# Three-layer compressed interaction network over gathered embeddings with dense head

A Trainium2 kernel in raw Bass, and a series of changes to it. Each change is traced through the code, then its result is given.

The kernel handles 1024 samples in eight tiles of 128, each cut into four groups of 32 and chunks of 8. Pool gathers one row per sample from each of 40 tables into `rows`, and the PE and ACT turn them into `e` and `eT` through PSUM banks. DVE forms products of field pairs, ACT and DVE split them into high and low parts, the PE sums them in `pX1`, and the second layer runs through the five `Y` banks, whose results DVE, ACT and Pool weight and add into `x2`. `pG` serves `G` and the third layer's partial sums, and the dense head runs partly beside the last tile in `pP` and then in the `Y` banks. Semaphore counts order the engines, some of them with an opening credit added at the start.

## The inputs

The reference program's inputs, by name, type and shape:

~~~text
dense_ctx: float32 [1024, 16]
ids: int32 [1024, 40]
tbl_0: float32 [12500, 16]
tbl_1: float32 [1000, 16]
tbl_2: float32 [1250, 16]
tbl_3: float32 [1000, 16]
tbl_4: float32 [12500, 16]
tbl_5: float32 [12500, 16]
tbl_6: float32 [12500, 16]
tbl_7: float32 [1000, 16]
tbl_8: float32 [1000, 16]
tbl_9: float32 [12500, 16]
tbl_10: float32 [1250, 16]
tbl_11: float32 [1250, 16]
tbl_12: float32 [1000, 16]
tbl_13: float32 [1000, 16]
tbl_14: float32 [1000, 16]
tbl_15: float32 [125000, 16]
tbl_16: float32 [125000, 16]
tbl_17: float32 [1000, 16]
tbl_18: float32 [1250, 16]
tbl_19: float32 [1000, 16]
tbl_20: float32 [1000, 16]
tbl_21: float32 [125000, 16]
tbl_22: float32 [125000, 16]
tbl_23: float32 [1250, 16]
tbl_24: float32 [12500, 16]
tbl_25: float32 [1000, 16]
tbl_26: float32 [1000, 16]
tbl_27: float32 [12500, 16]
tbl_28: float32 [12500, 16]
tbl_29: float32 [1250, 16]
tbl_30: float32 [1250, 16]
tbl_31: float32 [12500, 16]
tbl_32: float32 [1250, 16]
tbl_33: float32 [12500, 16]
tbl_34: float32 [125000, 16]
tbl_35: float32 [1250, 16]
tbl_36: float32 [12500, 16]
tbl_37: float32 [125000, 16]
tbl_38: float32 [125000, 16]
tbl_39: float32 [125000, 16]
W_top1: float32 [400, 512]
b_top1: float32 [512]
W_top2: float32 [512, 256]
b_top2: float32 [256]
W_top3: float32 [256, 1]
L0_rec_k0: float32 [128, 40, 40]
L0_rec_k1: float32 [128, 128, 40]
L0_rec_k2: float32 [128, 128, 40]
~~~

## The kernel

This version passes the check below.

~~~python
from contextlib import ExitStack
import numpy as np
import concourse.bass as bass
from concourse import mybir
B, M, D, H = 1024, 40, 16, 128
TILE_B, GROUP_B, CHUNK_B = 128, 32, 8
TILES = B // TILE_B
GROUPS = TILE_B // GROUP_B
CHUNKS = GROUP_B // CHUNK_B
TILE_CHUNKS = GROUPS * CHUNKS
NG = GROUP_B * D
NC = CHUNK_B * D
BANK_M = 512 // H
STEPS = M // BANK_M
GSTEPS = STEPS * CHUNKS
DVE_STEPS = (0, 3, 5, 8)
ACT_STEPS = (1, 2, 4, 6, 7, 9)
NDVE, NACT = len(DVE_STEPS), len(ACT_STEPS)
SUMMED = NACT - 1
STTS = NDVE * BANK_M
ADDS = SUMMED - 1
RING = 5
REP = 3
PR = REP * M
BLOCKS = (M // 2 + 1) // REP
SLOTS = 4
GM = M + 1
TABLES = M
PARTIALS = BANK_M + 2 + BANK_M
PIECE = 256
PIECES = ((0, 256), (256, 512), (512, 768), (768, 896), (896, 1024))
OUTPUTS = 7
BESIDE = OUTPUTS * (len(PIECES) - 1)
CREDIT_STT = 2 * BANK_M
CREDIT_ACT = 2
CREDIT_ADD = 3
CREDIT_ONE = 1
def build(nc, ids, tables, ident_in, mask_in, k0a_in, k0b_in, k1_in, k2_in, w1_in, w1d_in,
          b1_in, w2_in, b2_in, w3_in, dense_in, out):
    f32, f32r, i32 = mybir.dt.float32, mybir.dt.float32r, mybir.dt.int32
    ALU, ACT, AX = mybir.AluOpType, mybir.ActivationFunctionType, mybir.AxisListType
    ctx = ExitStack()
    with ctx:
        def sb(name, shape, dt=f32):
            return ctx.enter_context(nc.sbuf_tensor(name, shape, dt))
        def sem(name):
            return ctx.enter_context(nc.semaphore(name))
        idx = sb("idx", [TILE_B, M], i32)
        rows = sb("rows", [TILE_B, M, D])
        ident = sb("ident", [128, 128])
        mask = sb("mask", [128, CHUNK_B])
        w0H = sb("w0H", [PR, BLOCKS, H], f32r)
        w0L = sb("w0L", [PR, BLOCKS, H], f32r)
        k1H = sb("k1H", [H, M * H], f32r)
        k1L = sb("k1L", [H, M * H], f32r)
        k2 = sb("k2", [H, M, H])
        b1 = sb("b1", [128, 4])
        b2 = sb("b2", [128, 2])
        w1 = sb("w1", [128, 3, 512])
        w2 = sb("w2", [128, 4, 256])
        w3 = sb("w3", [128, 2])
        packed = sb("packed", [128, TILE_B * D])
        e = packed[0:M, :].rearrange("m (b d) -> m b d", d=D)
        dense = packed[64:64 + D, 0:B]
        w1d = packed[64:64 + D, B:B + 512]
        y = packed[96:97, 0:B]
        eT = sb("eT", [128, TILE_CHUNKS, M])
        eTg = sb("eTg", [128, 2, CHUNKS, M])
        eRep = sb("eRep", [PR, NG])
        prod = sb("prod", [PR, SLOTS, NG])
        prodH = sb("prodH", [PR, 2, NG], f32r)
        prodL = sb("prodL", [PR, 2, NG], f32r)
        xH = sb("xH", [H, NG], f32r)
        xL = sb("xL", [H, NG], f32r)
        scaled = sb("scaled", [128, 4, BANK_M * H])
        part = sb("part", [128, 2, PARTIALS, H])
        x2 = sb("x2", [128, 2, H])
        eBlk = sb("eBlk", [128, 2, CHUNKS, CHUNK_B, GM])
        G = sb("G", [H, 2, GM, TILE_B])
        z1 = sb("z1", [H, B])
        z2 = sb("z2", [H, B])
        z3 = sb("z3", [H, B])
        z3p = sb("z3p", [H, 3, TILE_B])
        h1 = sb("h1", [128, 4, PIECE])
        h2 = sb("h2", [128, 2, PIECE])
        Gflat = G[:, :, :, :].rearrange("p a m b -> p (a m b)")
        k1raw = Gflat[:, 0:M * H]
        w0a = Gflat[0:PR, M * H:M * H + BLOCKS * H]
        w0b = Gflat[0:PR, M * H + BLOCKS * H:M * H + 2 * BLOCKS * H]
        def bank(name):
            return ctx.enter_context(nc.psum_tensor(name, [128, 512], f32))
        Y = [bank(f"Y{i}") for i in range(RING)]
        pP = bank("pP")
        pX1, pG = bank("pX1"), bank("pG")
        FIRST_PREP = (Y[0], Y[1], Y[2], Y[3], Y[4], pP)
        e2 = nc.dram_tensor("e2", (2 * M, B * D), f32, kind="Internal").ap()
        idx_in, consts_in, w0_in, k1_loaded, tail_in = map(
            sem, ("idx_in", "consts_in", "w0_in", "k1_loaded", "tail_in"))
        gathered = sem("gathered")
        gather_near = sem("gather_near")
        w0_sum = sem("w0_sum")
        w0_high = sem("w0_high")
        k_ready = sem("k_ready")
        prep_ps = sem("prep_ps")
        e_copied = sem("e_copied")
        e_first = sem("e_first")
        e_stored = sem("e_stored")
        eT_ready = sem("eT_ready")
        rep_in = sem("rep_in")
        shift_in = [sem("shift_in01"), sem("shift_in23")]
        prod_ready = sem("prod_ready")
        prodH_ready = sem("prodH_ready")
        prodL_ready = sem("prodL_ready")
        prod_used = sem("prod_used")
        xH_ready = sem("xH_ready")
        xL_ready = sem("xL_ready")
        y_dve = sem("y_dve")
        y_act = sem("y_act")
        stt_done = sem("stt_done")
        act_done = sem("act_done")
        add_done = sem("add_done")
        x2_ready = sem("x2_ready")
        eTg_in = [sem("eTg_in0"), sem("eTg_in1")]
        eBlk_in = [sem("eBlk_in0"), sem("eBlk_in1")]
        g_ps = sem("g_ps")
        g_copied = sem("g_copied")
        z3_ps = sem("z3_ps")
        z3_copied = sem("z3_copied")
        z3_ready = sem("z3_ready")
        z2_ready = sem("z2_ready")
        blk_clear = sem("blk_clear")
        mlp_ps = sem("mlp_ps")
        mlp_act = sem("mlp_act")
        stored = sem("stored")
        block = ctx.enter_context(nc.Block())
        PRODUCT_AT = [3 + 7 * j // 2 for j in range(BLOCKS)]
        HIGH, LOW, ADD = 2, 3, 8
        PREP_AT = (5, 9, 13, 17, 22, 27)
        Z3_AT = ((0, 24), (0, 34), (1, 4))
        Z3_M = (0, 13, 26, M)
        DENSE_AT = [2 + 56 * n // 10 for n in range(BESIDE)]
        def dense_bank(n):
            return pP if n < BESIDE else Y[n % RING]
        def wait_bank_free(pe, S, s):
            c, i = divmod(s - RING, STEPS)
            C = S * CHUNKS + c
            if i in DVE_STEPS:
                pe.wait_ge(stt_done, BANK_M * (NDVE * C + DVE_STEPS.index(i) + 1) + CREDIT_STT)
            else:
                pe.wait_ge(act_done, NACT * C + ACT_STEPS.index(i) + 1 + CREDIT_ACT)
        def group_count(T, g):
            return T * (GROUPS // 2) + g // 2 + 1
        def in_steps(bank_work, others):
            for s in range(GSTEPS):
                for at, what in others:
                    if at == s:
                        what()
                bank_work(s)
            for at, what in others:
                if at >= GSTEPS:
                    what()
        def all_tiles(eng, tile):
            tile(0, True, False)
            with eng.Fori(1, TILES - 1) as t:
                tile(t, False, False)
            tile(TILES - 1, False, True)
        @block.sync
        def _(sp):
            sp.dma_start(idx[:, :], ids[0:TILE_B, :]).then_inc(idx_in, 16)
            sp.dma_start(ident[:, :], ident_in).then_inc(consts_in, 16)
            sp.dma_start(mask[:, :], mask_in).then_inc(consts_in, 16)
            sp.dma_start(w0a, k0a_in).then_inc(w0_in, 16)
            sp.dma_start(w0b, k0b_in).then_inc(w0_in, 16)
            sp.dma_start(k1raw, k1_in).then_inc(k1_loaded, 16)
            sp.dma_start(k2[:, :, :], k2_in).then_inc(tail_in, 16)
            sp.dma_start(b1[:, :], b1_in).then_inc(tail_in, 16)
            sp.dma_start(b2[:, :], b2_in).then_inc(tail_in, 16)
            sp.dma_start(w3[:, :], w3_in).then_inc(tail_in, 16)
            def store_e(T):
                sp.wait_ge(e_copied, 4 * (T + 1))
                for b0, b1_, done in ((0, GROUP_B, e_first), (GROUP_B, TILE_B, e_stored)):
                    n = (b1_ - b0) * D
                    src = e[:, b0:b1_, :].rearrange("m b d -> m (b d)")
                    dst = e2[:, bass.ds(T * TILE_B * D + b0 * D, n)]
                    for i in range(2):
                        sp.dma_start(dst[i * M:(i + 1) * M, :], src).then_inc(done, 16)
            def from_e2(S, row, *pattern):
                base = e2[row:row + 1, bass.ds(S * NG, NG)]
                return bass.AP(base.tensor, base.offset,
                               [(rows_ * B * D, n) for rows_, n in pattern] + [(1, NG)])
            def shifted(S, j0, n):
                for j in range(j0, j0 + n):
                    sp.dma_start(prod[:, j % SLOTS, :], from_e2(S, REP * j, (1, REP), (1, M))
                                 ).then_inc(shift_in[j0 % SLOTS // 2], 16)
            def first_blocks(S):
                later = not (isinstance(S, int) and S == 0)
                if later:
                    sp.wait_ge(prod_ready, BLOCKS * S)
                sp.dma_start(eRep[:, :], from_e2(S, 0, (0, REP), (1, M))).then_inc(rep_in, 16)
                if later:
                    sp.wait_ge(prodL_ready, BLOCKS * S - 1)
                shifted(S, 0, 2)
                if later:
                    sp.wait_ge(prodL_ready, BLOCKS * S)
                shifted(S, 2, 2)
            def last_blocks(S):
                sp.wait_ge(prodL_ready, BLOCKS * S + 2)
                shifted(S, 4, 2)
                sp.wait_ge(prodL_ready, BLOCKS * S + 3)
                shifted(S, 6, 1)
            def next_indices(T):
                sp.wait_ge(prep_ps, 6 * (T - 1) + 4)
                sp.dma_start(idx[:, :], ids[bass.ds(T * TILE_B, TILE_B), :]).then_inc(idx_in, 16)
            def scalars_of(T, g):
                S = T * GROUPS + g
                if g == 0:
                    sp.wait_ge(eT_ready, 2 * (T + 1))
                if not (isinstance(T, int) and S < 2):
                    sp.wait_ge(stt_done, STTS * CHUNKS * (S - 1) + CREDIT_STT)
                    sp.wait_ge(act_done, NACT * CHUNKS * (S - 1) + CREDIT_ACT)
                    sp.wait_ge(g_ps, CHUNKS * (S - 1) + CREDIT_ONE)
                src = eT[:, g * CHUNKS:(g + 1) * CHUNKS, :]
                sp.dma_start(eTg[:, g % 2, :, :], src).then_inc(eTg_in[g % 2], 16)
                for b in range(CHUNK_B):
                    n = slice(b * D, (b + 1) * D)
                    sp.dma_start(eBlk[n, g % 2, :, b, 0:M],
                                 eT[n, g * CHUNKS:(g + 1) * CHUNKS, :]).then_inc(eBlk_in[g % 2], 16)
            def group(T, g, nxt, after, store, indices):
                S = T * GROUPS + g
                if nxt:
                    last_blocks(S + 1)
                    scalars_of(T + (g + 1) // GROUPS, (g + 1) % GROUPS)
                if store:
                    store_e(T + 1)
                    sp.wait_ge(e_first, 32 * (T + 2))
                    sp.wait_ge(e_stored, 32 * (T + 2))
                if indices:
                    next_indices(T + 2)
                if after:
                    first_blocks(S + 2)
            def tile(T, prepare, indices, last):
                for g in range(GROUPS):
                    group(T, g, not (last and g == GROUPS - 1), not (last and g >= GROUPS - 2),
                          g == 2 and prepare, g == 2 and indices)
            next_indices(1)
            store_e(0)
            sp.wait_ge(e_first, 32)
            first_blocks(0)
            last_blocks(0)
            sp.wait_ge(blk_clear, 3)
            scalars_of(0, 0)
            sp.dma_start(w1[:, :, :], w1_in).then_inc(tail_in, 16)
            sp.dma_start(w1d[:, :], w1d_in).then_inc(tail_in, 16)
            sp.dma_start(w2[:, :, :], w2_in).then_inc(tail_in, 16)
            sp.dma_start(dense[:, :], dense_in).then_inc(tail_in, 16)
            sp.wait_ge(e_stored, 32)
            first_blocks(1)
            tile(0, True, True, False)
            with sp.Fori(1, TILES - 2) as T:
                tile(T, True, True, False)
            tile(TILES - 2, True, False, False)
            tile(TILES - 1, False, False, True)
            sp.wait_ge(tail_in, 128)
            sp.wait_ge(mlp_act, OUTPUTS * len(PIECES))
            sp.dma_start(out.rearrange("b one -> one b"), y[:, :]).then_inc(stored, 16)
            sp.wait_ge(stored, 16)
        @block.gpsimd
        def _(pool):
            pool.sem_inc(add_done, CREDIT_ADD)
            def gather(f):
                pool.indirect_dma_start(rows[:, f, :], None, tables[f],
                                        bass.IndirectOffsetOnAxis(idx[:, f:f + 1], 0)
                                        ).then_inc(gathered, 16)
            pool.wait_ge(idx_in, 16)
            for f in range(TABLES):
                gather(f)
            pool.sem_inc(gather_near, 1)
            pool.memset(eBlk[:, :, :, :, :], 0.0).then_inc(blk_clear, 1)
            pool.wait_ge(blk_clear, 1)
            pool.wait_ge(consts_in, 32)
            for slot in range(2):
                pool.tensor_copy(eBlk[:, slot, :, :, M],
                                 mask[:, None, :].to_broadcast([128, CHUNKS, CHUNK_B])
                                 ).then_inc(blk_clear, 1)
            early, late = 10, 8
            ahead = [3] * (TILE_CHUNKS - early)
            behind = [3] * 6 + [2] * 2
            assert sum(ahead) + sum(behind) == TABLES
            fields = {}
            f = 0
            for ch, n in [*zip(range(early, TILE_CHUNKS), ahead), *zip(range(late), behind)]:
                fields[ch] = list(range(f, f + n))
                f += n
            def tile(T, gather_next, gather_after):
                for ch in range(TILE_CHUNKS):
                    C = T * TILE_CHUNKS + ch
                    acc = part[:, ch % 2, 0:BANK_M, :].rearrange("p a h -> p (a h)")
                    due = list(fields.get(ch, ())) if (gather_after if ch >= early
                                                       else gather_next) else []
                    if ch == early and due:
                        pool.wait_ge(idx_in, 16 * (T + 3))
                    for i in range(1, SUMMED):
                        k = ch * SUMMED + i
                        pool.wait_ge(act_done, NACT * C + i + 1 + CREDIT_ACT)
                        if i == 1:
                            pool.wait_ge(x2_ready, C)
                            a, b_ = scaled[:, (k - 1) % 4, :], scaled[:, k % 4, :]
                        else:
                            pool.wait_ge(add_done, ADDS * C + (i - 1) + CREDIT_ADD)
                            a, b_ = acc, scaled[:, k % 4, :]
                        pool.tensor_tensor(acc, a, b_, ALU.add).then_inc(add_done, 1)
                        if due and i < 4:
                            gather(due.pop(0))
            pool.wait_ge(idx_in, 32)
            for ch in range(early, TILE_CHUNKS):
                for f in fields[ch]:
                    gather(f)
            tile(0, True, True)
            with pool.Fori(1, TILES - 2) as T:
                tile(T, True, True)
            tile(TILES - 2, True, False)
            tile(TILES - 1, False, False)
        @block.vector
        def _(dve):
            dve.sem_inc(stt_done, CREDIT_STT)
            dve.sem_inc(x2_ready, CREDIT_ONE)
            dve.wait_ge(w0_in, 32)
            dve.tensor_tensor(w0a, w0a, w0b, ALU.add).then_inc(w0_sum, 1)
            dve.wait_ge(w0_high, 1)
            dve.tensor_tensor(w0L[:, :, :].rearrange("p j h -> p (j h)"), w0a,
                              w0H[:, :, :].rearrange("p j h -> p (j h)").bitcast(f32),
                              ALU.subtract).then_inc(k_ready, 1)
            dve.wait_ge(w0_high, 2)
            dve.tensor_tensor(k1L[:, :], k1raw, k1H[:, :].bitcast(f32),
                              ALU.subtract).then_inc(k_ready, 1)
            def product(S, j):
                if j == 0:
                    dve.wait_ge(rep_in, 16 * (S + 1))
                if j % 2 == 0:
                    per_group = 64 if j % SLOTS == 0 else 48
                    dve.wait_ge(shift_in[j % SLOTS // 2],
                                per_group * S + (32 if j < SLOTS else per_group))
                p = prod[:, j % SLOTS, :]
                dve.tensor_tensor(p, p, eRep[:, :], ALU.mult).then_inc(prod_ready, 1)
            def product_l(S, j):
                dve.wait_ge(prodH_ready, BLOCKS * S + j + 1)
                dve.wait_ge(prod_used, BLOCKS * S + max(j - 1, 0))
                dve.tensor_tensor(prodL[:, j % 2, :], prod[:, j % SLOTS, :],
                                  prodH[:, j % 2, :].bitcast(f32),
                                  ALU.subtract).then_inc(prodL_ready, 1)
            def x_low(S, part_):
                lo, hi = ((0, 3 * NC), (3 * NC, NG))[part_]
                dve.wait_ge(xH_ready, 2 * S + part_ + 1)
                if part_:
                    dve.tensor_reduce(z1[:, bass.ds(S * GROUP_B, GROUP_B)],
                                      pX1[:, :].rearrange("h (b d) -> h b d", d=D),
                                      AX.X, ALU.add)
                dve.tensor_tensor(xL[:, lo:hi], pX1[:, lo:hi], xH[:, lo:hi].bitcast(f32),
                                  ALU.subtract).then_inc(xL_ready, 1)
            def sum_x2(C, slot):
                dve.wait_ge(add_done, ADDS * (C + 1) + CREDIT_ADD)
                dve.wait_ge(stt_done, STTS * (C + 1) + CREDIT_STT)
                dve.wait_ge(act_done, NACT * (C + 1) + CREDIT_ACT)
                dve.wait_ge(g_ps, C)
                dve.tensor_reduce(x2[:, slot, :], part[:, slot, :, :].rearrange("p a h -> p h a"),
                                  AX.X, ALU.add).then_inc(x2_ready, 1)
            def sum_z3(T):
                dve.wait_ge(z3_copied, 3 * (T + 1))
                dve.tensor_reduce(z3[:, bass.ds(T * TILE_B, TILE_B)],
                                  z3p[:, :, :].rearrange("h a b -> h b a"), AX.X,
                                  ALU.add).then_inc(z3_ready, 1)
            def group(T, g, nxt, prep, first, zero):
                S = T * GROUPS + g
                def bank_work(s):
                    c, i = divmod(s, STEPS)
                    if i not in DVE_STEPS:
                        return
                    C = S * CHUNKS + c
                    k = DVE_STEPS.index(i)
                    if s == 0:
                        dve.wait_ge(eTg_in[g % 2], 16 * group_count(T, g))
                    if k == 0:
                        dve.wait_ge(x2_ready, C)
                    dve.wait_ge(y_dve, NDVE * C + k + 1)
                    for q in range(BANK_M):
                        u = k * BANK_M + q
                        scalar = eTg[:, g % 2, c, i * BANK_M + q:i * BANK_M + q + 1]
                        y_q = Y[s % RING][:, q * H:(q + 1) * H]
                        acc = part[:, c % 2, BANK_M + u % 2, :]
                        if u < 2:
                            dve.tensor_scalar(acc, y_q, scalar, None,
                                              ALU.mult).then_inc(stt_done, 1)
                        else:
                            dve.wait_ge(stt_done, STTS * C + u - 1 + CREDIT_STT)
                            dve.scalar_tensor_tensor(acc, y_q, scalar, acc, ALU.mult,
                                                     ALU.add).then_inc(stt_done, 1)
                others = [(3, lambda: x_low(S, 1))]
                for c in range(CHUNKS):
                    if not (first and c == 0):
                        others.append((c * STEPS + 6, lambda c=c: sum_x2(
                            S * CHUNKS + c - 1, (c + 1) % 2)))
                if g == 1 and not zero:
                    others.append((10, lambda: sum_z3(T - 1)))
                if nxt:
                    for j, at in enumerate(PRODUCT_AT):
                        others.append((at, lambda j=j: product(S + 1, j)))
                        others.append((at + LOW, lambda j=j: product_l(S + 1, j)))
                    others.append((35, lambda: x_low(S + 1, 0)))
                in_steps(bank_work, others)
            def tile(T, first, last):
                for g in range(GROUPS):
                    end = g == GROUPS - 1
                    group(T, g, not (last and end), g == 2 and not last, first and g == 0, first)
            for j in range(BLOCKS + 1):
                if j < BLOCKS:
                    product(0, j)
                if j:
                    product_l(0, j - 1)
            x_low(0, 0)
            all_tiles(dve, tile)
            sum_x2(TILES * TILE_CHUNKS - 1, 1)
        @block.scalar
        def _(act):
            act.sem_inc(act_done, CREDIT_ACT)
            act.preload_act_table(ACT.Relu)
            act.wait_ge(w0_sum, 1)
            act.activation(w0H[:, :, :].rearrange("p j h -> p (j h)"), w0a,
                           ACT.Copy).then_inc(w0_high, 1)
            act.wait_ge(k1_loaded, 16)
            act.activation(k1H[:, :], k1raw, ACT.Copy).then_inc(w0_high, 1)
            def prep_e(T, r, bank=pP):
                act.wait_ge(prep_ps, 6 * T + r + 1)
                if r == 0 and not (isinstance(T, int) and T == 0):
                    act.wait_ge(e_first, 32 * T)
                    act.wait_ge(e_stored, 32 * T)
                src = bank[0:M, :].rearrange("m (d b) -> m b d", d=4)
                act.activation(e[:, :, 4 * r:4 * r + 4], src, ACT.Copy).then_inc(e_copied, 1)
            def prep_eT(T, r, bank=pP):
                act.wait_ge(prep_ps, 6 * T + 4 + r + 1)
                if r == 0 and not (isinstance(T, int) and T == 0):
                    act.wait_ge(eTg_in[1], 16 * (GROUPS // 2) * T)
                    act.wait_ge(eBlk_in[0], 16 * CHUNK_B * (GROUPS // 2) * T)
                    act.wait_ge(eBlk_in[1], 16 * CHUNK_B * (GROUPS // 2) * T)
                half = TILE_CHUNKS // 2
                act.activation(eT[:, r * half:(r + 1) * half, :].rearrange("n c m -> n (c m)"),
                               bank[:, 0:half * M], ACT.Copy).then_inc(eT_ready, 1)
            def product_h(S, j):
                act.wait_ge(prod_ready, BLOCKS * S + j + 1)
                act.wait_ge(prod_used, BLOCKS * S + max(j - 1, 0))
                act.activation(prodH[:, j % 2, :], prod[:, j % SLOTS, :],
                               ACT.Copy).then_inc(prodH_ready, 1)
            def x_high(S, part_):
                lo, hi = ((0, 3 * NC), (3 * NC, NG))[part_]
                act.wait_ge(prod_used, BLOCKS * (S + 1))
                act.activation(xH[:, lo:hi], pX1[:, lo:hi], ACT.Copy).then_inc(xH_ready, 1)
            def copy_G(C, T, ch):
                act.wait_ge(g_ps, C + 1 + CREDIT_ONE)
                dst = G[:, bass.ds(T % 2, 1), :, ch * CHUNK_B:(ch + 1) * CHUNK_B]
                act.activation(dst.rearrange("h one m b -> h (one b) m"),
                               pG[:, 0:CHUNK_B * GM].rearrange("h (b m) -> h b m", m=GM),
                               ACT.Copy).then_inc(g_copied, 1)
            def copy_z2(T):
                act.wait_ge(g_copied, TILE_CHUNKS * (T + 1))
                act.activation(z2[:, bass.ds(T * TILE_B, TILE_B)],
                               G[:, bass.ds(T % 2, 1), M, :].rearrange("h one b -> h (one b)"),
                               ACT.Copy).then_inc(z2_ready, 1)
            def activate(n):
                piece, k = divmod(n, OUTPUTS)
                lo, hi = PIECES[piece]
                w = hi - lo
                ps = dense_bank(n)[:, 0:w]
                if n == 0:
                    act.wait_ge(tail_in, 128)
                act.wait_ge(mlp_ps, n + 1)
                if k < 4:
                    a = act.activation(h1[:, k, 0:w], ps, ACT.Relu, bias=b1[:, k:k + 1])
                elif k < 6:
                    a = act.activation(h2[:, k - 4, 0:w], ps, ACT.Relu, bias=b2[:, k - 4:k - 3])
                else:
                    a = act.activation(y[:, lo:hi], ps[0:1, :], ACT.Copy)
                a.then_inc(mlp_act, 1)
            def copy_z3(T, w):
                act.wait_ge(z3_ps, 3 * T + w + 1)
                if w == 0 and not (isinstance(T, int) and T == 0):
                    act.wait_ge(z3_ready, T)
                act.activation(z3p[:, w, :], pG[:, 0:TILE_B], ACT.Copy).then_inc(z3_copied, 1)
            def group(T, g, nxt, prep, first, zero, last):
                S = T * GROUPS + g
                def bank_work(s):
                    c, i = divmod(s, STEPS)
                    if i not in ACT_STEPS:
                        return
                    C = S * CHUNKS + c
                    k = ACT_STEPS.index(i)
                    if s == ACT_STEPS[0]:
                        act.wait_ge(eTg_in[g % 2], 16 * group_count(T, g))
                    if k < SUMMED:
                        act.wait_ge(add_done, ADDS * C + k)
                        dst = scaled[:, (c * SUMMED + k) % 4, :]
                    else:
                        act.wait_ge(x2_ready, C)
                        dst = part[:, c % 2, BANK_M + 2:PARTIALS, :].rearrange("n a h -> n (a h)")
                    act.wait_ge(y_act, NACT * C + k + 1)
                    for q in range(BANK_M):
                        a = act.activation(dst[:, q * H:(q + 1) * H],
                                           Y[s % RING][:, q * H:(q + 1) * H], ACT.Copy,
                                           scale=eTg[:, g % 2, c, i * BANK_M + q:i * BANK_M + q + 1])
                    a.then_inc(act_done, 1)
                others = [(2, lambda: x_high(S, 1))]
                for c in range(CHUNKS):
                    ch = g * CHUNKS + c - 2
                    if not (first and c < 2):
                        others.append((c * STEPS + 2, lambda c=c, ch=ch: copy_G(
                            S * CHUNKS + c - 2, T if ch >= 0 else T - 1, ch % TILE_CHUNKS)))
                if g == 0 and not zero:
                    others.append((14, lambda: copy_z2(T - 1)))
                for w, (zg, at) in enumerate(Z3_AT):
                    if g == zg and not zero:
                        others.append((at + 6, lambda w=w: copy_z3(T - 1, w)))
                if prep:
                    for r in range(4):
                        others.append((PREP_AT[r] + 3, lambda r=r: prep_e(T + 1, r)))
                    for r in range(2):
                        others.append((PREP_AT[4 + r] + 3, lambda r=r: prep_eT(T + 1, r)))
                if last:
                    for n, at in enumerate(DENSE_AT):
                        if at // GSTEPS == g:
                            others.append((at % GSTEPS + 2, lambda n=n: activate(n)))
                if nxt:
                    for j, at in enumerate(PRODUCT_AT):
                        others.append((at + HIGH, lambda j=j: product_h(S + 1, j)))
                    others.append((34, lambda: x_high(S + 1, 0)))
                in_steps(bank_work, others)
            def tile(T, first, last):
                for g in range(GROUPS):
                    end = g == GROUPS - 1
                    group(T, g, not (last and end), g == 2 and not last, first and g == 0, first,
                          last)
            for r in range(4):
                prep_e(0, r, FIRST_PREP[r])
            for r in range(2):
                prep_eT(0, r, FIRST_PREP[4 + r])
            for j in range(BLOCKS):
                product_h(0, j)
            x_high(0, 0)
            all_tiles(act, tile)
            for ch in range(TILE_CHUNKS - 2, TILE_CHUNKS):
                copy_G((TILES - 1) * TILE_CHUNKS + ch, TILES - 1, ch)
            copy_z2(TILES - 1)
            act.wait_ge(z3_ps, 3 * (TILES - 1) + 1)
            act.activation(z3[:, B - TILE_B:B], pG[:, 0:TILE_B], ACT.Copy).then_inc(z3_ready, 1)
            for n in range(BESIDE, OUTPUTS * len(PIECES)):
                activate(n)
        @block.tensor
        def _(pe):
            pe.sem_inc(g_ps, CREDIT_ONE)
            def prep(T, r, bank=pP):
                pe.wait_ge(consts_in, 32)
                if r == 0:
                    pe.wait_ge(gathered, 16 * TABLES * (T + 1))
                if bank is pP and not (isinstance(T, int) and T == 0):
                    if r == 0:
                        pe.wait_ge(eT_ready, 2 * T)
                    elif r < 4:
                        pe.wait_ge(e_copied, 4 * T + r)
                    elif r == 5:
                        pe.wait_ge(eT_ready, 2 * T + 1)
                if r == 4:
                    pe.wait_ge(e_copied, 4 * T + 4)
                if r < 4:
                    for q in range(4):
                        ps, x = bank[0:M, q * TILE_B:(q + 1) * TILE_B], rows[:, :, 4 * r + q]
                        if q == 0:
                            pe.matmul(ps, x, ident[:, :], start=True, stop=True)
                        else:
                            a = pe.transpose(ps, x, ident[:, :])
                else:
                    half = TILE_CHUNKS // 2
                    for q in range(half):
                        c = (r - 4) * half + q
                        ps = bank[:, q * M:(q + 1) * M]
                        x = e[:, c * CHUNK_B:(c + 1) * CHUNK_B, :].rearrange("m b d -> m (b d)")
                        if q == 0:
                            pe.matmul(ps, x, ident[0:M, 0:M], start=True, stop=True)
                        else:
                            a = pe.transpose(ps, x, ident[0:M, 0:M])
                a.then_inc(prep_ps, 1)
            def add_block(S, j):
                pe.wait_ge(prodL_ready, BLOCKS * S + j + 1)
                if j == 0:
                    pe.wait_ge(xL_ready, 2 * S)
                pe.matmul(pX1[:, :], w0H[:, j, :], prodH[:, j % 2, :], start=j == 0, stop=False)
                pe.matmul(pX1[:, :], w0L[:, j, :], prodH[:, j % 2, :], start=False, stop=False)
                pe.matmul(pX1[:, :], w0H[:, j, :], prodL[:, j % 2, :], start=False,
                          stop=j == BLOCKS - 1).then_inc(prod_used, 1)
            def make_G(C, T, ch):
                g, c = divmod(ch, CHUNKS)
                slot = ch % 2
                pe.wait_ge(x2_ready, C + 1 + CREDIT_ONE)
                if c == 0:
                    pe.wait_ge(eBlk_in[g % 2], 16 * CHUNK_B * group_count(T, g))
                pe.wait_ge(g_copied, C)
                for w, (zg, at) in enumerate(Z3_AT):
                    if (g * GSTEPS + (c + 2) * STEPS + 1 - 11 < zg * GSTEPS + at
                            <= g * GSTEPS + (c + 2) * STEPS + 1):
                        if not (isinstance(T, int) and T == 0):
                            pe.wait_ge(z3_copied, 3 * (T - 1) + w + 1)
                pe.matmul(pG[:, 0:CHUNK_B * GM], x2[:, slot, :],
                          eBlk[:, g % 2, c, :, :].rearrange("n b m -> n (b m)"), start=True,
                          stop=True).then_inc(g_ps, 1)
            def z3_part(T, w, m0, m1, more=0):
                if m0 == Z3_M[w]:
                    pe.wait_ge(g_copied, TILE_CHUNKS * (T + 1) + more)
                for m in range(m0, m1):
                    a = pe.matmul(pG[:, 0:TILE_B], k2[:, m, :],
                                  G[:, bass.ds(T % 2, 1), m, :].rearrange("h one b -> h (one b)"),
                                  start=m == Z3_M[w], stop=m == Z3_M[w + 1] - 1)
                if m1 == Z3_M[w + 1]:
                    a.then_inc(z3_ps, 1)
            def dense_output(n):
                piece, k = divmod(n, OUTPUTS)
                lo, hi = PIECES[piece]
                b, w = slice(lo, hi), hi - lo
                ps = dense_bank(n)[:, 0:w]
                if n == 0:
                    pe.wait_ge(tail_in, 128)
                    pe.wait_ge(eT_ready, 2 * TILES)
                if 0 < n < BESIDE:
                    pe.wait_ge(mlp_act, n)
                if n == BESIDE:
                    pe.wait_ge(stt_done, STTS * TILES * TILE_CHUNKS + CREDIT_STT)
                    pe.wait_ge(act_done, NACT * TILES * TILE_CHUNKS + CREDIT_ACT)
                if n >= BESIDE + RING:
                    pe.wait_ge(mlp_act, n - RING + 1)
                if k == 0:
                    tiles = -(-hi // TILE_B)
                    pe.wait_ge(z2_ready, tiles)
                    pe.wait_ge(z3_ready, tiles)
                if k < 4:
                    o = slice(k * 128, (k + 1) * 128)
                    pe.matmul(ps, w1[:, 0, o], z1[:, b], start=True, stop=False)
                    pe.matmul(ps, w1[:, 1, o], z2[:, b], start=False, stop=False)
                    pe.matmul(ps, w1[:, 2, o], z3[:, b], start=False, stop=False)
                    a = pe.matmul(ps, w1d[:, o], dense[:, b], start=False, stop=True)
                elif k < 6:
                    pe.wait_ge(mlp_act, OUTPUTS * piece + 4)
                    for i in range(4):
                        a = pe.matmul(ps, w2[:, i, (k - 4) * 128:(k - 3) * 128], h1[:, i, 0:w],
                                      start=i == 0, stop=i == 3)
                else:
                    pe.wait_ge(mlp_act, OUTPUTS * piece + 6)
                    for i in range(2):
                        a = pe.matmul(ps[0:1, :], w3[:, i:i + 1], h2[:, i, 0:w],
                                      start=i == 0, stop=i == 1)
                a.then_inc(mlp_ps, 1)
            def group(T, g, nxt, prep_next, first, zero, last):
                S = T * GROUPS + g
                def bank_work(s):
                    c, i = divmod(s, STEPS)
                    if s == 0:
                        pe.wait_ge(xL_ready, 2 * S + 1)
                    if s == 3 * STEPS:
                        pe.wait_ge(xL_ready, 2 * S + 2)
                    if not (first and s < RING):
                        wait_bank_free(pe, S, s)
                    x, w = slice(c * NC, (c + 1) * NC), slice(i * 512, (i + 1) * 512)
                    pe.matmul(Y[s % RING][:, :], xH[:, x], k1H[:, w], start=True, stop=False)
                    pe.matmul(Y[s % RING][:, :], xH[:, x], k1L[:, w], start=False, stop=False)
                    pe.matmul(Y[s % RING][:, :], xL[:, x], k1H[:, w], start=False,
                              stop=True).then_inc(y_dve if i in DVE_STEPS else y_act, 1)
                others = []
                for c in range(CHUNKS):
                    ch = g * CHUNKS + c - 2
                    if not (first and c < 2):
                        others.append((c * STEPS + 1, lambda c=c, ch=ch: make_G(
                            S * CHUNKS + c - 2, T if ch >= 0 else T - 1, ch % TILE_CHUNKS)))
                for w, (zg, at) in enumerate(Z3_AT):
                    if g == zg and not zero:
                        ms = np.linspace(Z3_M[w], Z3_M[w + 1], 6).astype(int).tolist()
                        for q in range(5):
                            others.append((at + q, lambda w=w, a=ms[q], b=ms[q + 1]: z3_part(
                                T - 1, w, a, b, w + 1)))
                if prep_next:
                    for r, at in enumerate(PREP_AT):
                        others.append((at, lambda r=r: prep(T + 1, r)))
                if last:
                    for n, at in enumerate(DENSE_AT):
                        if at // GSTEPS == g:
                            others.append((at % GSTEPS, lambda n=n: dense_output(n)))
                if nxt:
                    for j, at in enumerate(PRODUCT_AT):
                        others.append((at + ADD, lambda j=j: add_block(S + 1, j)))
                in_steps(bank_work, others)
            def tile(T, first, last):
                for g in range(GROUPS):
                    end = g == GROUPS - 1
                    group(T, g, not (last and end), g == 2 and not last, first and g == 0, first,
                          last)
            pe.wait_ge(consts_in, 32)
            pe.wait_ge(gather_near, 1)
            for i in range(24):
                pe.matmul(pG[:, 0:128], ident[:, :], ident[:, :], start=True, stop=True)
            for r in range(6):
                prep(0, r, FIRST_PREP[r])
            pe.wait_ge(k_ready, 1)
            for j in range(BLOCKS):
                add_block(0, j)
            pe.wait_ge(k_ready, 2)
            all_tiles(pe, tile)
            for ch in range(TILE_CHUNKS - 2, TILE_CHUNKS):
                make_G((TILES - 1) * TILE_CHUNKS + ch, TILES - 1, ch)
            pe.wait_ge(g_copied, TILE_CHUNKS * TILES)
            for m in range(M):
                a = pe.matmul(pG[:, 0:TILE_B], k2[:, m, :], G[:, (TILES - 1) % 2, m, :],
                              start=m == 0, stop=m == M - 1)
            a.then_inc(z3_ps, 1)
            for n in range(BESIDE, OUTPUTS * len(PIECES)):
                dense_output(n)
def _constants():
    mask = (np.arange(128)[:, None] // D == np.arange(CHUNK_B)[None, :]).astype(np.float32)
    return np.eye(128, dtype=np.float32), mask
def kernel(**inputs):
    import concourse.bacc as bacc
    from concourse.bass_utils import run_bass_kernel_spmd
    x = {k: np.asarray(v) for k, v in inputs.items()}
    ident, mask = _constants()
    k0 = x["L0_rec_k0"]
    a = np.arange(M)
    k0a = np.zeros((BLOCKS, REP, M, H), np.float32)
    k0b = np.zeros((BLOCKS, REP, M, H), np.float32)
    for s in range(BLOCKS * REP):
        k0a[s // REP, s % REP] = k0[:, a, (a + s) % M].T
        if 0 < s < M // 2:
            k0b[s // REP, s % REP] = k0[:, (a + s) % M, a].T
    def by_row(k):
        return np.ascontiguousarray(k.transpose(1, 2, 0, 3).reshape(PR, BLOCKS * H))
    arrays = {
        "ids": x["ids"],
        **{f"tbl_{f}": x[f"tbl_{f}"] for f in range(TABLES)},
        "ident": ident, "mask": mask,
        "k0a": by_row(k0a), "k0b": by_row(k0b),
        "k1": x["L0_rec_k1"].transpose(1, 2, 0).reshape(H, M * H),
        "k2": x["L0_rec_k2"].transpose(1, 2, 0),
        "w1": x["W_top1"][0:3 * H].reshape(3, H, 512).transpose(1, 0, 2),
        "w1d": x["W_top1"][3 * H:],
        "b1": x["b_top1"].reshape(4, 128).T,
        "w2": x["W_top2"].reshape(4, 128, 256).transpose(1, 0, 2),
        "b2": x["b_top2"].reshape(2, 128).T,
        "w3": x["W_top3"].reshape(2, 128).T,
        "dense": x["dense_ctx"].T,
    }
    arrays = {f"in_{k}": np.ascontiguousarray(v) for k, v in arrays.items()}
    nc = bacc.Bacc("TRN2", target_bir_lowering=False, num_devices=1)
    aps = {k: nc.dram_tensor(k, v.shape, mybir.dt.from_np(v.dtype), kind="ExternalInput").ap()
           for k, v in arrays.items()}
    out = nc.dram_tensor("out", (B, 1), mybir.dt.float32, kind="ExternalOutput").ap()
    names = ("ident", "mask", "k0a", "k0b", "k1", "k2", "w1", "w1d", "b1", "w2", "b2",
             "w3", "dense")
    build(nc, aps["in_ids"], [aps[f"in_tbl_{f}"] for f in range(TABLES)],
          *[aps[f"in_{k}"] for k in names], out)
    r = run_bass_kernel_spmd(nc, [arrays], core_ids=[0])
    return r.results[0]["out"]
~~~

## The check

Each version is built for the chip and then run in the instruction-level simulator with its race detector on. The run must end, and the outputs must be finite and agree with the reference within bounds. A version can fail by a data race (a PSUM bank conflict among them), a semaphore race, a deadlock, NaN or inf, wrong values, a read of memory that it has not written, or a refusal by the build. The simulator fills memory that was never written with NaN and refuses most reads of bytes that still belong to an earlier tile.

## Change 1, to the kernel above

~~~diff
--- before.py
+++ after.py
@@ -274,7 +274,8 @@
             pool.wait_ge(idx_in, 16)
             for f in range(TABLES):
                 gather(f)
-            pool.sem_inc(gather_near, 1)
+                if f == TABLES - 4:
+                    pool.sem_inc(gather_near, 1)
             pool.memset(eBlk[:, :, :, :, :], 0.0).then_inc(blk_clear, 1)
             pool.wait_ge(blk_clear, 1)
             pool.wait_ge(consts_in, 32)
@@ -567,13 +568,11 @@
                         pe.wait_ge(eT_ready, 2 * T + 1)
                 if r == 4:
                     pe.wait_ge(e_copied, 4 * T + 4)
+                pe.wait_ge(consts_in, 32)
                 if r < 4:
                     for q in range(4):
-                        ps, x = bank[0:M, q * TILE_B:(q + 1) * TILE_B], rows[:, :, 4 * r + q]
-                        if q == 0:
-                            pe.matmul(ps, x, ident[:, :], start=True, stop=True)
-                        else:
-                            a = pe.transpose(ps, x, ident[:, :])
+                        a = pe.transpose(bank[0:M, q * TILE_B:(q + 1) * TILE_B],
+                                         rows[:, :, 4 * r + q], ident[:, :])
                 else:
                     half = TILE_CHUNKS // 2
                     for q in range(half):
@@ -698,7 +697,7 @@
                           last)
             pe.wait_ge(consts_in, 32)
             pe.wait_ge(gather_near, 1)
-            for i in range(24):
+            for i in range(10):
                 pe.matmul(pG[:, 0:128], ident[:, :], ident[:, :], start=True, stop=True)
             for r in range(6):
                 prep(0, r, FIRST_PREP[r])
~~~

The change signals gather_near after the fourth-last gather, runs ten opening matmuls in place of twenty-four, makes the first write of each e bank in prep a transpose, and repeats the consts_in wait. Two things are to be checked: whether every transpose in prep overwrites its columns without a preceding start=True matmul, and whether rows is read only after gathered reaches its full count.

For q from 0 to 3, `a = pe.transpose(bank[0:M, q * TILE_B:(q + 1) * TILE_B],` writes 128 columns, four disjoint ranges that fill the 512 of one bank. Each is a complete product with `ident`, a group of one instruction. The Trainium skill's page "PSUM — Partial Sum Buffer" gives a single matmul the `first_mm` flag and describes four transposes in one bank all flagged so: the flag clears written-bits, never data, and nothing accumulates. Each transpose thus replaces its own columns and keeps its neighbours' data, also where `pP` holds the previous step.

`gather_near` rises after 37 of 40 gathers are issued, and behind it stand ten matmuls that read only `ident`. `prep(0, 0)` waits for `gathered` at 640, which takes all 40 gathers. Later gathers cannot fill that count: they wait for `idx_in` at 32, and `next_indices(1)` first waits for `prep_ps` at 4, when `rows` has been read. The repeated `consts_in` wait asks for 32, the full sum of two loads.

Verdict: it passes the check.

Result: the version passed the check.

## Change 2, to the kernel above

~~~diff
--- before.py
+++ after.py
@@ -274,7 +274,8 @@
             pool.wait_ge(idx_in, 16)
             for f in range(TABLES):
                 gather(f)
-            pool.sem_inc(gather_near, 1)
+                if f == TABLES - 4:
+                    pool.sem_inc(gather_near, 1)
             pool.memset(eBlk[:, :, :, :, :], 0.0).then_inc(blk_clear, 1)
             pool.wait_ge(blk_clear, 1)
             pool.wait_ge(consts_in, 32)
@@ -468,7 +469,7 @@
                 piece, k = divmod(n, OUTPUTS)
                 lo, hi = PIECES[piece]
                 w = hi - lo
-                ps = dense_bank(n)[:, 0:w]
+                ps = pP[:, n % 2 * PIECE:n % 2 * PIECE + w]
                 if n == 0:
                     act.wait_ge(tail_in, 128)
                 act.wait_ge(mlp_ps, n + 1)
@@ -698,7 +699,7 @@
                           last)
             pe.wait_ge(consts_in, 32)
             pe.wait_ge(gather_near, 1)
-            for i in range(24):
+            for i in range(10):
                 pe.matmul(pG[:, 0:128], ident[:, :], ident[:, :], start=True, stop=True)
             for r in range(6):
                 prep(0, r, FIRST_PREP[r])
~~~

The change signals gather_near before the last gathers, runs ten opening matmuls, and makes activate read alternating halves of pP while dense_output still writes the bank from dense_bank. Two things are to be checked: whether rows is read only after all gathers have landed, and whether each half of pP that activate(n) reads holds the result of dense_output(n).

`gather_near` rises once 37 of the 40 gathers are issued, and only ten matmuls from `ident` into `pG` stand between it and `prep(0, 0)`. `prep(0, 0)` waits for `gathered` at `16 * TABLES * (T + 1)`, 640, which takes 16 from each of 40 gathers. `rows` is read only when all have landed.

For n below 28 `dense_output(n)` writes `pP` from column 0, while `activate(n)` reads `pP[:, n % 2 * PIECE:n % 2 * PIECE + w]`. At n = 1 the sums lie in columns 0 to 255, and `activate(1)`, once `mlp_ps` is 2, reads columns 256 to 511 on 128 partitions. Those columns have one earlier writer, `prep`. Its steps r < 4 fill 512 columns on partitions 0 to 39 alone. Its eT steps fill 8 × 40 = 320 columns on all 128 partitions. Columns 320 to 511 of partitions 40 to 127 were never written, so `activate(1)` reads unwritten PSUM. On a chip it would take leftovers in place of output 1.

Verdict: it reads memory that it has not written, or goes out of bounds.

Result: the version read memory that it had not written, or went out of bounds.

~~~text
RuntimeError: Attempt to read data for psum tensor pP (id: 6) accessed memory that's partially uninitialized
~~~

## Change 3, on top of change 1

~~~diff
--- before.py
+++ after.py
@@ -97,7 +97,6 @@
         idx_in, consts_in, w0_in, k1_loaded, tail_in = map(
             sem, ("idx_in", "consts_in", "w0_in", "k1_loaded", "tail_in"))
         gathered = sem("gathered")
-        gather_near = sem("gather_near")
         w0_sum = sem("w0_sum")
         w0_high = sem("w0_high")
         k_ready = sem("k_ready")
@@ -139,8 +138,6 @@
         Z3_AT = ((0, 24), (0, 34), (1, 4))
         Z3_M = (0, 13, 26, M)
         DENSE_AT = [2 + 56 * n // 10 for n in range(BESIDE)]
-        def dense_bank(n):
-            return pP if n < BESIDE else Y[n % RING]
         def wait_bank_free(pe, S, s):
             c, i = divmod(s - RING, STEPS)
             C = S * CHUNKS + c
@@ -274,8 +271,6 @@
             pool.wait_ge(idx_in, 16)
             for f in range(TABLES):
                 gather(f)
-                if f == TABLES - 4:
-                    pool.sem_inc(gather_near, 1)
             pool.memset(eBlk[:, :, :, :, :], 0.0).then_inc(blk_clear, 1)
             pool.wait_ge(blk_clear, 1)
             pool.wait_ge(consts_in, 32)
@@ -469,7 +464,7 @@
                 piece, k = divmod(n, OUTPUTS)
                 lo, hi = PIECES[piece]
                 w = hi - lo
-                ps = dense_bank(n)[:, 0:w]
+                ps = pP[:, n % 2 * PIECE:n % 2 * PIECE + w]
                 if n == 0:
                     act.wait_ge(tail_in, 128)
                 act.wait_ge(mlp_ps, n + 1)
@@ -568,7 +563,6 @@
                         pe.wait_ge(eT_ready, 2 * T + 1)
                 if r == 4:
                     pe.wait_ge(e_copied, 4 * T + 4)
-                pe.wait_ge(consts_in, 32)
                 if r < 4:
                     for q in range(4):
                         a = pe.transpose(bank[0:M, q * TILE_B:(q + 1) * TILE_B],
@@ -577,12 +571,10 @@
                     half = TILE_CHUNKS // 2
                     for q in range(half):
                         c = (r - 4) * half + q
-                        ps = bank[:, q * M:(q + 1) * M]
-                        x = e[:, c * CHUNK_B:(c + 1) * CHUNK_B, :].rearrange("m b d -> m (b d)")
-                        if q == 0:
-                            pe.matmul(ps, x, ident[0:M, 0:M], start=True, stop=True)
-                        else:
-                            a = pe.transpose(ps, x, ident[0:M, 0:M])
+                        a = pe.transpose(bank[:, q * M:(q + 1) * M],
+                                         e[:, c * CHUNK_B:(c + 1) * CHUNK_B, :].rearrange(
+                                             "m b d -> m (b d)"),
+                                         ident[0:M, 0:M])
                 a.then_inc(prep_ps, 1)
             def add_block(S, j):
                 pe.wait_ge(prodL_ready, BLOCKS * S + j + 1)
@@ -620,17 +612,12 @@
                 piece, k = divmod(n, OUTPUTS)
                 lo, hi = PIECES[piece]
                 b, w = slice(lo, hi), hi - lo
-                ps = dense_bank(n)[:, 0:w]
+                ps = pP[:, n % 2 * PIECE:n % 2 * PIECE + w]
                 if n == 0:
                     pe.wait_ge(tail_in, 128)
                     pe.wait_ge(eT_ready, 2 * TILES)
-                if 0 < n < BESIDE:
-                    pe.wait_ge(mlp_act, n)
-                if n == BESIDE:
-                    pe.wait_ge(stt_done, STTS * TILES * TILE_CHUNKS + CREDIT_STT)
-                    pe.wait_ge(act_done, NACT * TILES * TILE_CHUNKS + CREDIT_ACT)
-                if n >= BESIDE + RING:
-                    pe.wait_ge(mlp_act, n - RING + 1)
+                if n >= 2:
+                    pe.wait_ge(mlp_act, n - 1)
                 if k == 0:
                     tiles = -(-hi // TILE_B)
                     pe.wait_ge(z2_ready, tiles)
@@ -696,7 +683,7 @@
                     group(T, g, not (last and end), g == 2 and not last, first and g == 0, first,
                           last)
             pe.wait_ge(consts_in, 32)
-            pe.wait_ge(gather_near, 1)
+            pe.wait_ge(gathered, 16 * (TABLES - 5))
             for i in range(10):
                 pe.matmul(pG[:, 0:128], ident[:, :], ident[:, :], start=True, stop=True)
             for r in range(6):
~~~

The change removes gather_near for a wait on a partial count of gathered, makes all prep writes transposes, and runs every dense output through two halves of pP under one mlp_act wait. Two things are to be checked: whether dense_output may write one half of pP while activate reads the other, and whether the partial gathered wait is sound with several gathers in flight.

Both halves of `pP` lie in one 2 KiB bank. `if n >= 2:` leaves output 1 without a wait on `mlp_act`, so its matmuls into columns 256 to 511 can run while `activate(0)` reads columns 0 to 255 on the same partitions. Disjoint columns do not prevent a bank collision, so this is a fault, but one reached only in the last tile.

`pe.wait_ge(gathered, 16 * (TABLES - 5))` stands at the start of the PE's stream, before any `prep`, and is met first. It asks for 560, 35 times 16, while Pool issues 40 gathers on `gathered` with no wait between them. The Trainium skill's page "DMA: Bandwidth & Descriptors" says that the engines finish independently, each adding 1, and that an intermediate value does not tell which bytes have landed. Any of the 40 gathers may supply the count or be missing from it, so no definite event meets this wait: a semaphore race. The wait alone would not harm a chip, since it gates ten matmuls on `ident` and `prep` waits for 640.

Verdict: it fails with a semaphore race.

Result: the version failed with a semaphore race.

~~~text
SemaphoreRace: PE (I-8680) waits for semaphore $105 gathered >= 560, which can be met by Pool (I-763) (incremented it to 16), Pool (I-766) (incremented it to 32), Pool (I-769) (incremented it to 48), Pool (I-772) (incremented it to 64), Pool (I-775) (incremented it to 80), Pool (I-778) (incremented it to 96), Pool (I-781) (incremented it to 112), Pool (I-784) (incremented it to 128), Pool (I-787) (incremented it to 144), Pool (I-790) (incremented it to 160), Pool (I-793) (incremented it to 176), Pool (I-796) (incremented it to 192), Pool (I-799) (incremented it to 208), Pool (I-802) (incremented it to 224), Pool (I-805) (incremented it to 240), Pool (I-808) (incremented it to 256), Pool (I-811) (incremented it to 272), Pool (I-814) (incremented it to 288), Pool (I-817) (incremented it to 304), Pool (I-820) (incremented it to 320), Pool (I-823) (incremented it to 336), Pool (I-826) (incremented it to 352), Pool (I-829) (incremented it to 368), Pool (I-832) (incremented it to 384), Pool (I-835) (incremented it to 400), Pool (I-838) (incremented it to 416), Pool (I-841) (incremented it to 432), Pool (I-844) (incremented it to 448), Pool (I-847) (incremented it to 464), Pool (I-850) (incremented it to 480), Pool (I-853) (incremented it to 496), Pool (I-856) (incremented it to 512), P [cut]
~~~

## Change 4, to the kernel above

~~~diff
--- before.py
+++ after.py
@@ -561,6 +561,8 @@
                 if bank is pP and not (isinstance(T, int) and T == 0):
                     if r == 0:
                         pe.wait_ge(eT_ready, 2 * T)
+                        if not (isinstance(T, int) and T == 1):
+                            pe.wait_ge(z3_ready, T - 1)
                     elif r < 4:
                         pe.wait_ge(e_copied, 4 * T + r)
                     elif r == 5:
@@ -600,11 +602,6 @@
                 if c == 0:
                     pe.wait_ge(eBlk_in[g % 2], 16 * CHUNK_B * group_count(T, g))
                 pe.wait_ge(g_copied, C)
-                for w, (zg, at) in enumerate(Z3_AT):
-                    if (g * GSTEPS + (c + 2) * STEPS + 1 - 11 < zg * GSTEPS + at
-                            <= g * GSTEPS + (c + 2) * STEPS + 1):
-                        if not (isinstance(T, int) and T == 0):
-                            pe.wait_ge(z3_copied, 3 * (T - 1) + w + 1)
                 pe.matmul(pG[:, 0:CHUNK_B * GM], x2[:, slot, :],
                           eBlk[:, g % 2, c, :, :].rearrange("n b m -> n (b m)"), start=True,
                           stop=True).then_inc(g_ps, 1)
~~~

The change removes the z3_copied waits from make_G and adds a z3_ready wait before the first prep step of later tiles. Two things are to be checked: whether copy_z3 has read each partial sum in pG before make_G overwrites it, and whether the z3_ready count that prep awaits is always reached without waiting on prep itself.

In group 0 the five pieces of `z3_part` for w = 0 run at PE steps 24 to 28, and ACT's `copy_z3` for w = 0 stands at its step 30. At PE step 31 `make_G` for `ch` = 1 writes `pG[:, 0:CHUNK_B * GM]`. Its `g_copied` wait at C covers `copy_G` of chunk C - 1, ACT step 22. Its `x2_ready` wait covers chunk C's sums, ACT steps up to 19. The ring waits up to PE step 30 reach ACT step 24. None of them includes step 30. `make_G` can therefore write `pG` while `copy_z3` reads it: one bank, all quadrants, two engines unordered. The partial sum may also be overwritten before it is copied.

The new wait in `prep(T, 0)` asks for `z3_ready` at `T - 1`. `sum_z3(T - 2)` raises it to that in group 1 of tile T - 1, after three `copy_z3` calls in groups 0 and 1. `prep(T, 0)` stands in group 2, so no circle arises, but it comes too late to protect `pG`. The result is a data race on `pG`.

Verdict: it fails with a data race.

Result: the version failed with a data race.

~~~text
PsumBankConflict: PSUM bank conflict (core 0): Activation READ(pG) and the earlier PE WRITE(pG) both use PSUM bank 7, partitions 0-31, and nothing orders them: the earlier instruction is PE instruction #815 and engine Activation is only synchronized with PE instructions through #811. Two engines may not access one 2048-byte PSUM bank within the same 32-partition quadrant at the same time, reads included and whether or not their bytes overlap (here partitions 0-127 on PE and 0-127 on Activation): the bank is one single-ported RAM per partition and the hardware does not arbitrate. On trn2 the NEFF runs to completion and NRT reports TRAINIUM_NC_ERROR_TYPE_PSUM_COLLISION (NRT_EXEC_COMPLETED_WITH_ERR, code 1004), a colliding read can return corrupted data and a colliding Activation or DVE write is mostly dropped; measured for every pairing of a PE write, an Activation read or write and a DVE read or write in one block, clean across quadrants and across banks. Order the two with a semaphore wait, or put them on different banks. (neuron-cc's scheduler fences such pairs, in a pass concourse does not run; Tile serializes the accesses to each PSUM bank.)
[cut]
~~~

## Change 5, to the kernel above

~~~diff
--- before.py
+++ after.py
@@ -139,8 +139,6 @@
         Z3_AT = ((0, 24), (0, 34), (1, 4))
         Z3_M = (0, 13, 26, M)
         DENSE_AT = [2 + 56 * n // 10 for n in range(BESIDE)]
-        def dense_bank(n):
-            return pP if n < BESIDE else Y[n % RING]
         def wait_bank_free(pe, S, s):
             c, i = divmod(s - RING, STEPS)
             C = S * CHUNKS + c
@@ -274,7 +272,8 @@
             pool.wait_ge(idx_in, 16)
             for f in range(TABLES):
                 gather(f)
-            pool.sem_inc(gather_near, 1)
+                if f == TABLES - 4:
+                    pool.sem_inc(gather_near, 1)
             pool.memset(eBlk[:, :, :, :, :], 0.0).then_inc(blk_clear, 1)
             pool.wait_ge(blk_clear, 1)
             pool.wait_ge(consts_in, 32)
@@ -468,7 +467,7 @@
                 piece, k = divmod(n, OUTPUTS)
                 lo, hi = PIECES[piece]
                 w = hi - lo
-                ps = dense_bank(n)[:, 0:w]
+                ps = pP[:, n % 2 * PIECE:n % 2 * PIECE + w]
                 if n == 0:
                     act.wait_ge(tail_in, 128)
                 act.wait_ge(mlp_ps, n + 1)
@@ -621,7 +620,7 @@
                 piece, k = divmod(n, OUTPUTS)
                 lo, hi = PIECES[piece]
                 b, w = slice(lo, hi), hi - lo
-                ps = dense_bank(n)[:, 0:w]
+                ps = pP[:, n % 2 * PIECE:n % 2 * PIECE + w]
                 if n == 0:
                     pe.wait_ge(tail_in, 128)
                     pe.wait_ge(eT_ready, 2 * TILES)
@@ -698,7 +697,7 @@
                           last)
             pe.wait_ge(consts_in, 32)
             pe.wait_ge(gather_near, 1)
-            for i in range(24):
+            for i in range(10):
                 pe.matmul(pG[:, 0:128], ident[:, :], ident[:, :], start=True, stop=True)
             for r in range(6):
                 prep(0, r, FIRST_PREP[r])
~~~

The change signals gather_near earlier, runs ten opening matmuls, and places every dense output in alternating halves of pP for both dense_output and activate, leaving the waits in dense_output as they were. Two things are to be checked: whether rows is read only after gathered is complete, and whether those waits hold each rewrite of a pP half until activate has read it.

`gather_near` rises when 37 of 40 gathers are issued, and behind it the PE runs ten matmuls that read `ident` and write `pG`. `prep(0, 0)` has its own wait for `gathered` at 640, all 40 gathers at 16 each, so `rows` is read only when complete.

For 0 < n < 28 `pe.wait_ge(mlp_act, n)` makes the PE wait for `activate(n - 1)`, and `pP` is never shared. Output 28 waits for the full `stt_done` and `act_done`. The next `mlp_act` wait on a bank starts at `BESIDE + RING`, 33, and outputs 29, 30 and 31 have k = 1, 2 and 3, so the waits under `k == 0` and `k >= 4` do not apply either. Once output 28 raises `mlp_ps` to 29, `activate(28)` reads `pP[:, 0:128]` while the PE runs on through those three outputs. Outputs 29 and 31 write columns 256 to 383 of the same bank, and output 30 writes the very columns being read. Nothing orders these writes against the read: a data race on `pP`.

Verdict: it fails with a data race.

Result: the version failed with a data race.

~~~text
PsumBankConflict: PSUM bank conflict (core 0): Activation READ(pP) and the earlier PE WRITE(pP) both use PSUM bank 5, partitions 0-31, and nothing orders them: the earlier instruction is PE instruction #5343 and engine Activation is only synchronized with PE instructions through #5334. Two engines may not access one 2048-byte PSUM bank within the same 32-partition quadrant at the same time, reads included and whether or not their bytes overlap (here partitions 0-127 on PE and 0-127 on Activation): the bank is one single-ported RAM per partition and the hardware does not arbitrate. On trn2 the NEFF runs to completion and NRT reports TRAINIUM_NC_ERROR_TYPE_PSUM_COLLISION (NRT_EXEC_COMPLETED_WITH_ERR, code 1004), a colliding read can return corrupted data and a colliding Activation or DVE write is mostly dropped; measured for every pairing of a PE write, an Activation read or write and a DVE read or write in one block, clean across quadrants and across banks. Order the two with a semaphore wait, or put them on different banks. (neuron-cc's scheduler fences such pairs, in a pass concourse does not run; Tile serializes the accesses to each PSUM bank.)
[cut]
~~~

## Change 6, to the kernel above

~~~diff
--- before.py
+++ after.py
@@ -274,7 +274,8 @@
             pool.wait_ge(idx_in, 16)
             for f in range(TABLES):
                 gather(f)
-            pool.sem_inc(gather_near, 1)
+                if f == TABLES - 4:
+                    pool.sem_inc(gather_near, 1)
             pool.memset(eBlk[:, :, :, :, :], 0.0).then_inc(blk_clear, 1)
             pool.wait_ge(blk_clear, 1)
             pool.wait_ge(consts_in, 32)
@@ -698,7 +699,7 @@
                           last)
             pe.wait_ge(consts_in, 32)
             pe.wait_ge(gather_near, 1)
-            for i in range(24):
+            for i in range(10):
                 pe.matmul(pG[:, 0:128], ident[:, :], ident[:, :], start=True, stop=True)
             for r in range(6):
                 prep(0, r, FIRST_PREP[r])
~~~

The change signals gather_near after the fourth-last gather is issued rather than after the last, and shortens the opening run of matmuls into pG from twenty-four to ten. Two things are to be checked: whether prep reads rows only after gathered shows all gathers complete, and whether no later use of pG depends on the number of opening matmuls.

Pool raises `gather_near` at `f == TABLES - 4`, when 37 gathers have been issued, and the PE's wait for 1 then releases ten matmuls whose operands are both `ident`, loaded under `consts_in` at 32. The first reader of `rows` is `prep(0, 0)`, which waits for `gathered` at `16 * TABLES * (T + 1)`. For tile 0 that is 640, 16 from each of 40 gathers. Gathers for the next tile need `idx_in` at 32, which `next_indices(1)` provides only after `prep_ps` reaches 4. So no later gather can stand in for a missing one.

The opening matmuls write `pG[:, 0:128]` with `start=True, stop=True` and raise no semaphore. `copy_G` waits for `g_ps`, raised by `make_G`, whose `start=True` matmul writes all 8 × 41 = 328 columns that are copied. The z3 copies wait for `z3_ps`, after a group whose first matmul has `start=m == Z3_M[w]`. Every read value is freshly overwritten, and no count depends on ten or twenty-four.

Verdict: it passes the check.

Result: the version passed the check.
